# A change to a kernel

A Trainium2 kernel in raw Bass for eight cores. Each change is traced through the code before it is run; then its result is given, and at the end why.

## The inputs

The reference program's inputs, by name, type and shape, before any split over the cores:

~~~text
L0_attn_a_x: float32 [8, 512, 128]
L0_attn_a_qkv_w: float32 [384, 128]
L0_attn_a_qkv_b: float32 [384]
L0_attn_a_proj_w: float32 [128, 128]
L0_attn_a_proj_b: float32 [128]
L0_attn_b_Wq: float32 [16, 128, 64]
L0_attn_b_Wk: float32 [16, 128, 64]
L0_attn_b_Wv: float32 [16, 128, 64]
L0_attn_b_Wo: float32 [16, 64, 128]
L0_attn_b_bq: float32 [16, 64]
L0_attn_b_bk: float32 [16, 64]
L0_attn_b_bv: float32 [16, 64]
L0_attn_b_bo: float32 [128]
L0_ffn_ln_gamma: float32 [128]
L0_ffn_ln_beta: float32 [128]
L0_ffn_fc1_q: int32 [128, 512]
L0_ffn_fc1_scales: float32 [1, 512]
L0_ffn_fc1_bias: float32 [512]
L0_ffn_fc2_q: int32 [512, 128]
L0_ffn_fc2_scales: float32 [4, 128]
L0_ffn_fc2_bias: float32 [128]
~~~

## The kernel

This version passes the check below. Parts that the changes do not touch are left out, as marked.

~~~python
from contextlib import ExitStack
import numpy as np
import concourse.bass as bass
from concourse import mybir
F32 = mybir.dt.float32
F32R = mybir.dt.float32r
BF16 = mybir.dt.bfloat16
I32 = mybir.dt.int32
ALU = mybir.AluOpType
ACT = mybir.ActivationFunctionType
AX = mybir.AxisListType
CORES = 8
P = 128
D = 128
B, N = 8, 512
TT = N // P
EPS = 1e-5
HA, DA = 16, 8
HL = HA // CORES
NG = 4
GP = 4
BPG = GP // HL
ROWS = N // (P // DA)
TOK = P // DA
UNITS = NG * GP * TT
AHEAD = 20
HB, DB = 16, 64
NP = HB // 2
# ... lines 29 to 34 left out
SCALE_B = float(DB) ** -0.5
MASKED = -1e30
R = range(2)
# ... lines 38 to 41 left out
def columns(widths, name):
    names = list(widths)
    start = sum(widths[n] for n in names[:names.index(name)])
    return slice(start, start + widths[name])
# ... lines 46 to 48 left out
def tiles_of(c):
    return slice(c, TT, FU)
class FeedForward:
    def __init__(self, nc, ctx, spent, banks, out_banks):
# ... lines 53 to 70 left out
        self.Y = [x.rearrange("p (f n) -> p f n", f=FT) for x in cut(HB * DB, FT * NU)]
        sem = lambda n: ctx.enter_context(nc.semaphore(f"f_{n}"))
# ... lines 73 to 100 left out
    def count(self, layer, c, of=1, k=None):
        return (layer * FU + c) * of + (of if k is None else k)
def program(nc, d, out):
    with ExitStack() as ctx:
        sb = lambda n, s, t: ctx.enter_context(nc.sbuf_tensor(n, s, t))
        sem = lambda n: ctx.enter_context(nc.semaphore(n))
        bank = [ctx.enter_context(nc.psum_tensor(f"bank{k}", [P, N], F32)) for k in range(8)]
# ... lines 108 to 117 left out
        RAW = sb("b_raw", [P, HB * DB + NP * 2 * P], F32)
        WV = RAW[:, 0:HB * DB]
        WQK = RAW[:, HB * DB:].rearrange("p (j q n) -> p j q n", j=NP, q=2)
# ... lines 121 to 125 left out
        WVH = sb("b_wv_hi", [P, HB * DB], F32R)
        WVL = sb("b_wv_lo", [P, HB * DB], F32R)
        WH = sb("b_wqk_hi", [P, NP, 2, P], F32R)
        WL = sb("b_wqk_lo", [P, NP, 2, P], F32R)
# ... lines 130 to 132 left out
        MINUS_HALF = sb("minus_half", [P, TT * BPG], F32)
# ... lines 134 to 141 left out
        XN0 = sb("a_xn", [P, BPG, TT, P], F32)
        XT0 = sb("a_xt", [P, BPG, N], F32)
        ROT0 = sb("a_rotated", [P, N], F32)
        LESS0 = sb("a_minus_hi", [P, N], F32)
        SEL = sb("a_select", [P, 2 * P], F32R)
        PARTS0 = sb("a_rotated_parts", [P, 2, N], F32R)
        VT = sb("a_v_turned", [BPG * 32, N], F32)
        VS = [sb(f"a_v_stack{g}", [P, TT, GP, 32], F32) for g in range(NG)]
        NMW = [sb(f"a_neg_max{r}", [P, TT, P], F32) for r in R]
        PR = [sb(f"a_probs{kt}", [P, GP, N], F32) for kt in range(TT)]
        OT = sb("a_o_t", [P, N], F32)
        RDA = sb("a_recip_den", [P, TT, GP], F32)
        OX = sb("a_o_rows", [ROWS, GP, TOK, DA], F32)
        OCT = sb("a_o_cols", [P, N], F32)
        MH = DB
        XTH = sb("b_xt_hi", [P, N], F32R)
        XTL = sb("b_xt_lo", [P, N], F32R)
        Q1 = [sb(f"b_q1_{r}", [P, 2, N], F32R) for r in R]
        K1 = [sb(f"b_k1_{r}", [P, 2, N], F32R) for r in R]
        Q2 = [sb(f"b_q2_{r}", [P, 2, N], F32R) for r in R]
        K2 = [sb(f"b_k2_{r}", [P, 2, N], F32R) for r in R]
        GATHER = sb("b_gather_den", [P, 2, 32], F32)
        SPREAD = sb("b_spread_den", [P, TT, P], F32)
        EYE = sb("b_eye", [P, P], BF16)
        MQ = sb("b_mask_q", [P, 2, P], BF16)
        NM = [sb(f"b_neg_max{r}", [P, TT, 2], F32) for r in R]
        RDC = [sb(f"b_recip_den{r}", [P, P], F32) for r in R]
        XN = [XN0[:], PR[3][:, 0:2, :].rearrange("p b (t d) -> p b t d", t=TT)]
        XT = [XT0[:], PR[3][:, 2:4, :]]
        ROT = [ROT0[:], PR[2][:, 0, :]]
        LESS = [LESS0[:], PR[2][:, 1, :]]
# ... lines 173 to 182 stand in the diff
        Z = [PR[2][:, r, :] for r in R]
        RD = [PR[2][:, 2 + r, :] for r in R]
        VB = XA[:].rearrange("p b t d -> p (b t d)").rearrange("p (t e) -> p t e", t=TT)
        pM, pS, pO, pX = [bank[0], bank[1], bank[6]], bank[2:4], bank[4], bank[5]
        pT = [bank[2:4], bank[2:4], [bank[7], bank[7]], [bank[7], bank[7]]]
        pQK = [bank[4], bank[2], bank[7], bank[7]]
        pV = [bank[4], bank[3], bank[7], bank[7]]
        pSel = [(bank[7], bank[5]), (bank[2], bank[4]), (bank[7], bank[7]), (bank[7], bank[7])]
        SET = [0, 1, 0, 0]
        BEFORE = [-1, -1, 0, 2]
        bM, bA, bB, bZ, bO, bT = bank[0:2], bank[2:4], bank[4], bank[5], bank[6], bank[7]
        first_in = sem("first_in")
        wide_in = sem("wide_in")
        later_in = sem("later_in")
        ffn_w_in = sem("ffn_w_in")
        b_w_in = sem("b_w_in")
        arrived = [sem(f"xa_in{k}") for k in range(NG + 1)]
        xa_in = [arrived[k] for k in (0, 1, 2, 2, 3, 3, 4, 4)]
        x_in = sem("x_in")
        pool_set = sem("pool_set")
        v_set = sem("v_set")
# ... lines 204 to 210 left out
        x_biased = sem("x_biased")
        masks_set = sem("masks_set")
        wqk_ready = sem("wqk_ready")
        a_stats_done = sem("a_stats_done")
        a_mv_done = sem("a_mv_done")
        a_var_done = sem("a_var_done")
        a_neg_done = sem("a_neg_done")
        a_rstd_done = sem("a_rstd_done")
        xn_ready = sem("a_xn_ready")
        xn_by_pool = sem("a_xn_by_pool")
        xt_turned = sem("a_xt_turned")
        xt_copied = sem("a_xt_copied")
        qk_done = sem("a_qk_done")
        v_done = sem("a_v_done")
        rot_done = sem("a_rot_done")
        v_ready = sem("a_v_ready")
        vt_copied = sem("a_vt_copied")
        v_turned = sem("a_v_turned")
        hi_done = sem("a_hi_done")
        lo_done = sem("a_lo_done")
        sel_copied = sem("a_sel_copied")
# ... lines 232 to 239 stand in the diff
        max_added = sem("a_max_added")
        s_filled = sem("a_s_filled")
        exp_done = sem("a_exp_done")
        pv_done = sem("a_pv_done")
        ot_copied = sem("a_ot_copied")
        o_turned = sem("a_o_turned")
        o_recip = sem("a_o_recip")
        o_done = sem("a_o_done")
        oc_turned = sem("a_oc_turned")
        oc_copied = sem("a_oc_copied")
        q_mm = sem("b_q_mm")
        k_mm = sem("b_k_mm")
        b_hi = sem("b_hi")
        b_lo = sem("b_lo")
        copied = [sem(f"b_copied{r}") for r in R]
        stacks_set = sem("b_stacks_set")
        rows_picked = sem("b_rows_picked")
        sm_filled = sem("b_sm_filled")
        sm_reduced = sem("b_sm_reduced")
        nm_turned = sem("b_nm_turned")
        max_in = sem("b_max_in")
# ... lines 261 to 268 left out
        rd_copied = [sem(f"b_rd_copied{r}") for r in R]
# ... lines 270 to 274 left out
        pairs = [(bank[7], bank[6]), (bank[0], bank[1])]
        RD_STEP = 16 * 2 * TT
        def hi_count(i, qk, h):
            before = 3 * h if i == 0 else (1 + qk) * h + 2 * qk
            return 6 * i + before + (1 + (2 * qk if i == 0 else qk))
        F = FeedForward(nc, ctx, RAW, pairs, (bank[4], bank[2]))
        v_banks = [[pairs[0], pairs[0]], [(bZ, bB), (bZ, bO)]]
        block = ctx.enter_context(nc.Block())
        STEPS = {
            "turn_x0": {2: -10, 3: 7}, "turn_x1": {2: -9, 3: 9}, "project": {2: -7, 3: 11}, "rotate": {2: -6, 3: 12},
            "project_v": {0: -19, 1: -13, 2: -5, 3: 13}, "turn_v": {0: -17, 1: -11, 2: -3, 3: 15},
            "values": {0: -16, 1: -10, 2: -2, 3: 15},
            "select_q": {1: -16, 2: 0, 3: 17}, "select_k": {1: -14, 2: 4, 3: 19},
        }
        LAST_STATISTICS = -AHEAD + 4
        LAST_STEP = UNITS + 9
        POOL_FROM = 3
        FILL = {UNITS + 3: 6, UNITS + 5: 10, UNITS + 7: 6}
        FFN_STEP = 41
        def unit_at(k, stage):
            return next((u for u, step in STEPS[stage].items() if step == k), None)
# ... lines 296 to 301 stand in the diff
            return (*bM, bT if i == 0 else bZ)[part]
        def projected_b(i, qk):
            return bA[qk] if i == 0 else bO if (i, qk) == (1, 0) else bM[qk]
        @block.sync
        def _(sp):
            def load_batches(b, n):
# ... lines 308 to 322 stand in the diff
            def spread_recip(i):
                r = i % 2
                sp.wait_ge(recip_done, i + 1)
                wait(sp, z_done, i - 1)
                for h in R:
                    for t in range(TT):
                        row = 32 * t + 16 * h
                        sp.dma_start(RD[r][h * DB:(h + 1) * DB, t * P:(t + 1) * P],
                                     RDC[r][row:row + 1, :].unsqueeze(1).broadcast_to([1, DB, P])).then_inc(rd_copied[r], 16)
            load_batches(0, 1)
            load_batches(1, 1)
            sp.dma_start(C1[:], d["first"]).then_inc(first_in, 16)
            load_batches(2, 2)
            load_batches(4, 2)
            sp.dma_start(CW[:], d["wide"].partition_broadcast(P)).then_inc(wide_in, 16)
            load_batches(6, 2)
            sp.dma_start(X[:], d["x_own"].rearrange("(t p) d -> p t d", p=P)).then_inc(x_in, 16)
            sp.dma_start(C2[:], d["later"]).then_inc(later_in, 16)
            sp.dma_start(Q1W[:], d["fc1_q"]).then_inc(ffn_w_in, 16)
            sp.dma_start(Q2W[:], d["fc2_q"].rearrange("(f p) n -> p f n", p=P)).then_inc(ffn_w_in, 16)
# ... lines 343 to 350 stand in the diff
                if i >= 2:
                    spread_recip(i - 2)
            for c in range(FU):
                sp.wait_ge(F.x_new, F.count(1, c))
                sp.dma_start(out.rearrange("(t p) d -> p t d", p=P)[:, tiles_of(c), :], X[:, tiles_of(c), :])\
                    .then_inc(stored, 16)
            sp.wait_ge(stored, 16 * FU)
        @block.gpsimd
        def _(pool):
            def low_1():
                pool.wait_ge(hi_done, 2)
                hi, lo = PARTS[SET[1]]
                nc.gpsimd.tensor_tensor(lo, ROT[SET[1]], hi.bitcast(F32), ALU.subtract).then_inc(lo_done, 1)
            def root(b):
                pool.wait_ge(a_var_done, b + 1)
                nc.gpsimd.tensor_tensor(a_rstd[:, b], a_ve[:, b], MINUS_HALF[:, 0:TT], ALU.pow).then_inc(a_rstd_done, 1)
            def norm(u, batches=range(BPG)):
                b = slice(u * BPG + batches[0], (u + 1) * BPG)
                nc.gpsimd.tensor_scalar(a_neg_mean[:, b], a_mv[:, b, :, 0], -1.0, None, ALU.mult).then_inc(a_neg_done, 1)
                pool.wait_ge(a_neg_done, u)
                pool.wait_ge(a_rstd_done, BPG * (u + 1))
                for bl in batches:
                    b = u * BPG + bl
                    if u > 1:
                        pool.wait_ge(xt_turned, BEFORE[u] * BPG + bl + 1)
                    for t in range(TT):
# ... lines 377 to 386 stand in the diff
                for _ in w.shape[2:]:
                    zero = zero.unsqueeze(2)
                zero = zero.broadcast_to(list(w.shape))
                nc.gpsimd.tensor_tensor(hi, w, zero, ALU.add).then_inc(w_step, 1)
                pool.wait_ge(w_step, n)
                nc.gpsimd.tensor_tensor(lo, w, hi.bitcast(F32), ALU.subtract).then_inc(done, 1)
            split.steps = 0
            def ffn_weights():
                pool.wait_ge(ffn_w_in, 32)
                pool.wait_ge(wide_in, 16)
                nc.gpsimd.tensor_scalar(W1[:], Q1W[:], -128.0, None, ALU.add).then_inc(w_step, 1)
                nc.gpsimd.tensor_scalar(W2[:], Q2W[:], -128.0, None, ALU.add).then_inc(w_step, 1)
                nc.gpsimd.tensor_scalar(B2H[:], wide("b2"), 0.5, None, ALU.mult).then_inc(ffn_ready, 1)
                split.steps += 2
                pool.wait_ge(w_step, split.steps)
                nc.gpsimd.tensor_tensor(W1[:], W1[:], wide("fc1_s"), ALU.mult).then_inc(w_step, 1)
                split.steps += 1
                nc.gpsimd.tensor_tensor(W2[:], W2[:], wide("fc2_s").rearrange("p (f n) -> p f n", f=FT), ALU.mult)\
                    .then_inc(ffn_ready, 1)
                pool.wait_ge(w_step, split.steps)
                split(W1[:], W1H[:], W1L[:], ffn_ready)
            def value_weights():
                pool.wait_ge(b_w_in, 48)
                split(WV[:], WVH[:], WVL[:], wv_ready)
            def query_weights_hi(j):
                zero = ZERO[:].unsqueeze(2).unsqueeze(3).broadcast_to([P, 2, 2, P])
                nc.gpsimd.tensor_tensor(WH[:, j:j + 2], WQK[:, j:j + 2], zero, ALU.add).then_inc(w_step, 1)
# ... lines 414 to 420 stand in the diff
                pool.wait_ge(later_in, 16)
                for j in range(NP):
                    last = nc.gpsimd.tensor_copy(BVW[:, j, :], later("bv")[:, j:j + 1].broadcast_to([P, P]))
                last.then_inc(bias_wide, 1)
            def bias_x():
                pool.wait_ge(x_in, 16)
                pool.wait_ge(wide_in, 16)
                nc.gpsimd.tensor_tensor(X[:], X[:], wide("bp").unsqueeze(1).broadcast_to([P, TT, P]), ALU.add)\
                    .then_inc(x_biased, 1)
            def masks():
                nc.gpsimd.memset(MQ[:], MASKED).then_inc(masks_set, 1)
                nc.gpsimd.memset(SPREAD[:], 1.0).then_inc(masks_set, 1)
                nc.gpsimd.memset(GATHER[:], 0.0).then_inc(masks_set, 1)
                nc.gpsimd.memset(EYE[:], 1.0).then_inc(masks_set, 1)
                pool.wait_ge(masks_set, 4)
                nc.gpsimd.affine_select(out=MQ[:], in_=MQ[:], compare_op=ALU.is_gt, fill=0.0, base=0,
                                        pattern=[[0, 2], [1, P]], channel_multiplier=-1).then_inc(masks_set, 1)
                nc.gpsimd.affine_select(out=EYE[:], in_=EYE[:], compare_op=ALU.is_equal, fill=0.0, base=0,
                                        pattern=[[-1, P]], channel_multiplier=1).then_inc(masks_set, 1)
                nc.gpsimd.affine_select(out=SPREAD[:].rearrange("p t (h c) -> p t h c", h=2),
                                        in_=SPREAD[:].rearrange("p t (h c) -> p t h c", h=2),
                                        compare_op=ALU.is_equal, fill=0.0, base=0,
                                        pattern=[[-32, TT], [-16, 2], [0, DB]], channel_multiplier=1)\
# ... lines 444 to 469 left out
                    PB[h].rearrange("p (a n) -> p a n", n=P)[:, 0:TT:TT - 1, :]
                nc.gpsimd.affine_select(out=blocks, in_=blocks, compare_op=ALU.is_ge, fill=0.0, base=0,
                                        pattern=[[0, 2], [1, P]], channel_multiplier=-1).then_inc(probs_masked, 1)
            def den_first(i, h):
                pool.wait_ge(probs_masked, i * 4 + h * 2 + 1)
                wait(pool, den_done, i)
                nc.gpsimd.tensor_tensor(DS[h][:], PA[h][:, 0, P:N], PA[h][:, 1, 0:N - P], ALU.add).then_inc(den_step, 1)
            def den_rest(i, h):
                pool.wait_ge(probs_masked, i * 4 + h * 2 + 2)
                for k in range(2):
                    pool.wait_ge(den_step, i * 6 + h * 3 + k + 1)
                    cols = slice(P + k * P, N - P)
                    nc.gpsimd.tensor_tensor(DS[h][:, cols], DS[h][:, cols], PB[h][:, k * 3 * P:k * 2 * P + 2 * P],
                                            ALU.add).then_inc(den_step, 1)
            nc.gpsimd.memset(MINUS_HALF[:], -0.5).then_inc(pool_set, 1)
            nc.gpsimd.memset(ZERO[:], 0.0).then_inc(pool_set, 1)
            for r in R:
                nc.gpsimd.memset(NMW[r][:], 0.0).then_inc(nm_set, 1)
            for g in range(NG):
                nc.gpsimd.memset(VS[g][:], 0.0).then_inc(v_set, 1)
            pool.wait_ge(v_set, NG)
# ... lines 491 to 509 stand in the diff
            for j in range(0, NP, 2):
                query_weights_hi(j)
            spread_bias()
            masks()
            roots(0, 0)
            residual(0, 0)
            for j in range(0, NP, 2):
                query_weights_lo(j)
            roots(0, 1)
            residual(0, 1)
            root3(0, 0)
            bias_out(0, 0)
            root3(0, 1)
            bias_out(0, 1)
            for i in range(NP - 1):
                for h in R:
                    mask_probs(i, h, 0)
                    den_first(i, h)
                    mask_probs(i, h, 1)
                    den_rest(i, h)
            for h in R:
# ... lines 531 to 537 left out
        def _(pe):
            def turn_x(u, bl):
                if (b := u * BPG + bl) < POOL_FROM:
# ... lines 541 to 543 left out
                if u == 1 or u > 1 and bl == 1:
                    pe.wait_ge(xt_copied, bl + 1 if u == 1 else u * BPG + 1)
                elif u > 1:
                    pe.wait_ge(stacked, 2 * u if u == 3 else 1)
# ... lines 548 to 550 left out
            def project(u):
                pe.wait_ge(xt_copied, BPG * (u + 1))
                for rot in range(2):
                    for bl in range(BPG):
                        k = (rot * BPG + bl) * 32
# ... lines 556 to 558 left out
            def project_v(u):
                pe.wait_ge(rot_done, u + 1)
                for bl in range(BPG):
                    last = nc.tensor.matmul(pV[u][32 * bl:32 * bl + 32, :], first("wv"), XT[SET[u]][:, bl, :],
                                            start=True, stop=True)
                last.then_inc(v_done, 1)
            def turn_v(u):
                pe.wait_ge(vt_copied, u + 1)
                w = BPG * 32
                for t in range(TT):
                    last = nc.tensor.transpose(pV[u][:, t * w:(t + 1) * w], VT[:, t * P:(t + 1) * P], IDENT[0:w, 0:w])
                last.then_inc(v_turned, 1)
            def select(u, qk):
                pe.wait_ge(hi_done, u + 1)
                pe.wait_ge(lo_done, u + 1)
                pe.wait_ge(sel_copied, 1)
                if u == 1 and qk == 1:
                    pe.wait_ge(v_ready, 1)
                elif u > 1 and qk == 0:
                    pe.wait_ge(v_ready, u + 1)
                elif u > 1:
                    pe.wait_ge(stacked, 2 * u + 1)
                rows = SEL[:, qk * P:(qk + 1) * P]
                for part in range(2):
                    last = nc.tensor.matmul(pSel[u][qk][:], rows, PARTS[SET[u]][part],
# ... lines 584 to 600 stand in the diff
                    nc.tensor.matmul(to[:, 0:2 * P], SEL[:, 0:P], SEL[:], start=True, stop=True)
            def warm_up(n):
                pe.wait_ge(nm_set, 2)
                for _ in range(n):
                    nc.tensor.matmul(pM[2][:, 0:P], NMW[0][:, 0, :], NMW[0][:, 0, :], start=True, stop=True)
            def turn_max(g):
                pe.wait_ge(max_reduced, (g + 1) * GP * TT)
                wait(pe, max_added, g)
                wait(pe, oc_copied, g - 1)
                for qt in range(TT):
                    last = nc.tensor.transpose(pX[:, qt * P:(qt + 1) * P], NMW[g % 2][:, qt, :], IDENT)
                last.then_inc(max_turned, 1)
            def score_unit(n):
                g, kt, p = n // (GP * TT), n // GP % TT, n % GP
                pe.wait_ge(max_added, g + 1)
                if n < 2:
                    pe.wait_ge(stacked, 4)
                    pe.wait_ge(v_ready, 2)
                if n < UNITS - GP * TT + 2:
                    wait(pe, exp_done, n - 1)
                elif n < UNITS - GP * TT + 4:
# ... lines 622 to 629 stand in the diff
                if kt == 0:
                    pe.wait_ge(v_ready, g + 1)
                    wait(pe, ot_copied, g)
                for p in range(GP):
                    last = nc.tensor.matmul(pO[32 * p:32 * p + 32, :], VS[g][:, kt, p, :], PR[kt][:, p, :],
                                            start=(kt == 0), stop=(kt == TT - 1), skip_group_check=True)
                last.then_inc(pv_done, 1)
            def turn_out(g, half):
                if half == 0:
                    pe.wait_ge(ot_copied, g + 1)
                    pe.wait_ge(max_added, min(g + 2, NG))
                    wait(pe, oc_copied, g)
                for j in range(half * TOK // 2, (half + 1) * TOK // 2):
                    m, k = 32 * (j % 4), j // 4
                    tokens = OT[:, j % TT * P + k:(j % TT + 1) * P:TOK // TT]
                    last = nc.tensor.matmul(pX[m:m + 32, k * 36:(k + 1) * 36], tokens, first("sel_out"),
                                            start=True, stop=True)
                last.then_inc(o_turned, 1)
            def turn_rows(g):
                pe.wait_ge(o_done, g + 1)
                for p in range(GP):
                    bl, hl = divmod(p, HL)
                    at = (hl * BPG + bl) * ROWS
# ... lines 653 to 655 left out
            def project_out(c):
                a, _ = F.banks[c]
                pe.wait_ge(oc_copied, NG // FU * (c + 1))
# ... lines 659 to 661 left out
                else:
                    pe.wait_ge(exp_done, UNITS)
# ... lines 664 to 668 left out
            def turn_h(layer, c):
                _, b = F.banks[c]
                pe.wait_ge(F.h_ready, F.count(layer, c))
                if layer == 0:
                    pe.wait_ge(max_reduced, UNITS)
# ... lines 674 to 676 left out
            def fc1_tiles(c, part):
                return [(slice((2 * part + k) * P, (2 * part + k + 1) * P), F.banks[c][part][:, k * NU:(k + 1) * NU])
# ... lines 679 to 704 left out
            def values(layer, c, k):
# ... lines 706 to 708 left out
                xt = slice(t * P, (t + 1) * P)
                for half in range(2):
                    to = v_banks[c][k][half][:]
                    w = slice(half * N, (half + 1) * N)
# ... lines 713 to 721 left out
            def sum_bias(j):
                pe.wait_ge(bias_wide, 1)
                pe.wait_ge(b_w_in, 48)
                pe.wait_ge(stacked, 2 * NG)
                nc.tensor.matmul(bank[7][:, 0:P], BVW[:, j, :], WO[:, j, :], start=(j == 0), stop=(j == NP - 1))\
                    .then_inc(bias_sum, 1)
            def project_b(i, qk):
# ... lines 729 to 736 left out
                nc.tensor.matmul(to, WL[:, i, qk, :], XTH[:], start=False, stop=False)
# ... lines 738 to 740 left out
            def smax_unit(i, h, part):
# ... lines 742 to 757 left out
                for qt, keys in ((0, to[:, 0:256]), (1, to[:, 256:512])) if part == 0 else \
                        ((part + 1, to[:, 0:(part + 2) * P]),):
                    nc.tensor.matmul(keys, Q1[r][:, h, qt * P:(qt + 1) * P], K1[r][:, h, 0:max(256, (qt + 1) * P)],
                                     start=(part > 0 or qt == 0), stop=False, skip_group_check=True)
# ... lines 762 to 764 left out
                else:
                    last = nc.tensor.matmul(keys[:, qt * P:(qt + 1) * P], EYE[:], MQ[:, 0, :], start=False, stop=True,
                                            skip_group_check=True)
                last.then_inc(sm_filled, 1)
            def turn_max_b(i):
# ... lines 770 to 773 left out
                for qt in range(TT):
                    last = nc.tensor.transpose(bT[0:2, qt * P:(qt + 1) * P], NM[i % 2][:, qt, :], IDENT)
                last.then_inc(nm_turned, 1)
            def scores_b(i, h, part):
# ... lines 778 to 785 left out
                for kt in (2 * part, 2 * part + 1):
                    q0 = min(kt * P, 256)
                    n = N - q0
                    to = bA[kt][:, 0:n] if part == 0 else bB[:, (kt - 2) * 256:(kt - 2) * 256 + n]
                    keys = slice(kt * P, (kt + 1) * P)
                    nc.tensor.matmul(to, K1[r][:, h, keys], Q1[r][:, h, q0:N], start=(kt < 3), stop=False,
                                     skip_group_check=True)
                    last = nc.tensor.matmul(to, K2[r][:, h, keys], Q2[r][:, h, q0:N], start=False, stop=True,
                                            skip_group_check=True)
                last.then_inc(st_filled, 1)
            def pv_b(i, kt):
                pe.wait_ge(probs_masked, i * 4 + (3 if kt < 2 else 4))
                if kt == 0:
                    wait(pe, z_copied, i)
                for h in R:
                    probs = PA[h][:, kt, 0:N - kt * P] if kt < 2 else \
                        PB[h][:, (kt - 2) * 256 + (kt - 2) * P:(kt - 1) * 256]
                    v = VB[:, kt, (2 * i + h) * DB:(2 * i + h + 1) * DB]
                    last = nc.tensor.matmul(bZ[h * DB:(h + 1) * DB, kt * P:N], v, probs,
                                            start=(kt == 0), stop=(kt == TT - 1), skip_group_check=True)
                last.then_inc(b_pv, 1)
            def denominators(i):
# ... lines 808 to 811 left out
                for h in R:
# ... lines 813 to 831 left out
            keep_busy(4, pM[2])
            turn_x(0, 0)
            keep_busy(2, pM[2])
            turn_x(0, 1)
            keep_busy(4, pM[2])
            project(0)
            keep_busy(8, pM[2])
# ... lines 839 to 843 left out
            for k in range(-AHEAD, LAST_STEP):
                if k + AHEAD < UNITS:
# ... lines 846 to 848 left out
                if 0 <= k < UNITS:
                    score_unit(k)
                if (u := unit_at(k, "turn_x0")) is not None:
                    turn_x(u, 0)
                if (u := unit_at(k, "turn_x1")) is not None:
                    turn_x(u, 1)
                if (u := unit_at(k, "project")) is not None:
                    project(u)
                for qk in range(2):
                    if (u := unit_at(k, ("select_q", "select_k")[qk])) is not None:
                        select(u, qk)
                if (u := unit_at(k, "project_v")) is not None:
                    project_v(u)
                if (u := unit_at(k, "turn_v")) is not None:
                    turn_v(u)
                if (g := at_step(k, -3)) is not None:
                    turn_max(g)
                for kt in range(TT):
                    if (g := at_step(k, 6 + 4 * kt)) is not None:
                        pv(g, kt)
                for half in range(2):
                    if (g := at_step(k, 20 + half)) is not None:
                        turn_out(g, half)
                if (g := at_step(k, 23)) is not None:
# ... lines 873 to 905 left out
            pe.wait_ge(stacks_set, 2)
# ... lines 907 to 914 left out
            for i in range(NP):
# ... lines 916 to 943 left out
                for kt in range(TT):
                    pv_b(i, kt)
# ... lines 946 to 965 left out
        def _(act):
            def copy_xt(u, bl):
                act.wait_ge(xt_turned, u * BPG + bl + 1)
# ... lines 969 to 971 left out
            def copy_vt(u):
                act.wait_ge(v_done, u + 1)
                wait(act, v_turned, u)
                nc.scalar.activation(VT[:], pV[u][0:BPG * 32, :], ACT.Identity, bias=first("bv")[0:BPG * 32])\
# ... lines 976 to 980 left out
            def less(u, qk):
                act.wait_ge(sel_done, 2 * u + qk + 1)
                wait(act, stacked, 2 * u if qk == 0 else 2 * u + 1)
# ... lines 984 to 986 left out
            def exp_unit(n):
                g, kt, p = n // (GP * TT), n // GP % TT, n % GP
                act.wait_ge(s_filled, n + 1)
                wait(act, pv_done, (g - 1) * TT + kt + 1)
                nc.scalar.activation(PR[kt][:, p, :], score_bank(n)[:], ACT.Exp, scale=SCALE_A).then_inc(exp_done, 1)
# ... lines 992 to 995 left out
            def copy_rows(g):
                act.wait_ge(oc_turned, g + 1)
                w = BPG * ROWS
# ... lines 999 to 1027 left out
            def high_b(i, qk, heads=R):
# ... lines 1029 to 1032 left out
                for h in heads:
                    for half in range(1 + qk):
                        nc.scalar.activation(dst[r][half * DB:(half + 1) * DB, h, :], projected_b(i, qk)[h * DB:(h + 1) * DB, :],
                                             ACT.Identity, bias=later(bias)[0:DB, 2 * i + h:2 * i + h + 1])\
                            .then_inc(b_hi, 1)
            def max_rows(i):
                act.wait_ge(nm_turned, i + 1)
                act.wait_ge(stacks_set, 2)
                wait(act, st_filled, 4 * (i - 1))
                both = bT[0:2, :].rearrange("p (o n) -> p o n", o=1).to_broadcast([2, 2, N])
                nc.scalar.activation(Q2[i % 2][MH:MH + 2], both, ACT.Copy).then_inc(max_in, 1)
            def exp_b(i, h, part):
                act.wait_ge(st_filled, i * 4 + h * 2 + part + 1)
                if part == 0:
                    wait(act, b_pv, 4 * i)
                    wait(act, den_done, i)
                    for kt in range(2):
                        n = N - kt * P
                        last = nc.scalar.activation(PA[h][:, kt, 0:n], bA[kt][:, 0:n], ACT.Exp, scale=SCALE_B)
# ... lines 1052 to 1073 left out
            for k in range(-AHEAD, LAST_STEP):
                if 0 <= k < UNITS:
                    exp_unit(k)
                if (u := unit_at(k, "turn_x0")) is not None:
                    copy_xt(u, 0)
                if (u := unit_at(k, "turn_x1")) is not None:
                    copy_xt(u, 1)
                if (u := unit_at(k, "rotate")) is not None:
                    high(u)
                if (u := unit_at(k, "project_v")) is not None:
                    copy_vt(u)
                for qk in range(2):
                    if (u := unit_at(k, ("select_q", "select_k")[qk])) is not None:
                        less(u, qk)
                if (g := at_step(k, 18)) is not None:
                    copy_out(g)
                if (g := at_step(k, 24)) is not None:
# ... lines 1091 to 1093 left out
                if k == UNITS + 3:
# ... lines 1095 to 1104 left out
            act.wait_ge(s_filled, UNITS)
            for h in R:
# ... lines 1107 to 1135 left out
        def _(dve):
# ... lines 1137 to 1150 left out
            def norm_a(b):
                u, bl = divmod(b, BPG)
# ... lines 1153 to 1155 left out
                                                   a_rstd[:, b, t:t + 1], ALU.subtract, ALU.mult)
                last.then_inc(xn_ready, 1)
            def rotate(u):
                dve.wait_ge(qk_done, u + 1)
                wait(dve, hi_done, BEFORE[u] + 1)
                nc.vector.scalar_tensor_tensor(ROT[SET[u]], pQK[u][:], first("bqk"), first("rot"), ALU.add, ALU.mult)\
                    .then_inc(rot_done, 1)
            def low(u):
                dve.wait_ge(hi_done, u + 1)
                hi, lo = PARTS[SET[u]]
                nc.vector.tensor_tensor(lo, ROT[SET[u]], hi.bitcast(F32), ALU.subtract)\
                    .then_inc(lo_done, 1)
            def values_a(u):
                dve.wait_ge(v_turned, u + 1)
                dve.wait_ge(v_set, 2 * NG)
                src = pV[u][:, 0:TT * BPG * 32].rearrange("p (t b c) -> p t b c", t=TT, b=BPG)[:, :, :, 0:HL * DA]
                for bl in range(BPG):
                    last = nc.vector.tensor_copy(VS[u][:, :, bl * HL:(bl + 1) * HL, 0:DA],
                                                 src[:, :, bl].rearrange("p t (h d) -> p t h d", h=HL))
                last.then_inc(v_ready, 1)
            def stack(u, qk):
# ... lines 1177 to 1185 stand in the diff
                    .then_inc(max_reduced, 1)
            def add_max(g):
                dve.wait_ge(max_turned, g + 1)
                nc.vector.tensor_tensor(QS[g][:], pX[:], QS[g][:].bitcast(F32), ALU.add).then_inc(max_added, 1)
            def finish(g):
                dve.wait_ge(o_turned, 2 * g + 2)
                o = pX[:, 0:4 * 36].rearrange("p (k c) -> p k c", k=4)
                nc.vector.reciprocal(RDA[:], o[:, :, 32:36]).then_inc(o_recip, 1)
                dve.wait_ge(o_recip, g + 1)
                wait(dve, oc_turned, g)
                for m in range(4):
                    part = slice(32 * m, 32 * m + 32)
                    dst = OX[:, :, m:TOK:4, :].rearrange("r h k d -> r k h d")
                    last = nc.vector.tensor_tensor(dst, o[part, :, 0:32].rearrange("p k (h d) -> p k h d", h=GP),
                                                   RDA[part].unsqueeze(3).broadcast_to([32, 4, GP, DA]), ALU.mult)
                last.then_inc(o_done, 1)
            def x_middle(c):
                a, _ = F.banks[c]
                dve.wait_ge(F.projected, F.count(0, c))
                dve.wait_ge(x_biased, 1)
                nc.vector.tensor_tensor(X[:, tiles_of(c), :], a[:, 0:NU].rearrange("p (t n) -> p t n", t=TU),
# ... lines 1207 to 1238 left out
                dve.wait_ge(F.rstd_done, F.count(layer, c, 2))
                normalize(F.XN, F.mv, F.rstd[c][:, 0, :], c).then_inc(F.xn_ready, 1)
            def split_h(layer, c):
                dve.wait_ge(F.ht_copied, F.count(layer, c, 2))
                nc.vector.tensor_tensor(F.HTL[c][:], F.HT[c][:], F.HTH[c][:].bitcast(F32), ALU.subtract)\
                    .then_inc(F.ht_lo, 1)
            def x_final(layer, c):
                dve.wait_ge(F.fc2_done, F.count(layer, c))
                dve.wait_ge(F.xr_ready, F.count(layer, c))
                nc.vector.scalar_tensor_tensor(X[:, tiles_of(c), :], F.out_banks[c][:, 0:NU].rearrange("p (t n) -> p t n", t=TU),
                                               0.5, F.XR[c][:], ALU.mult, ALU.add).then_inc(F.x_new, 1)
            def norm3(layer, c):
                dve.wait_ge(F.rstd3_done, F.count(layer, c))
                normalize(F.XN3, F.mv3, F.rstd3[c], c).then_inc(F.xn3_ready, 1)
            def turn_lo(layer, c):
                _, b = F.banks[c]
                dve.wait_ge(F.xt_hi, F.count(layer, c))
                cut = lambda tensor: tensor[:].rearrange("p (t n) -> p t n", t=TT)[:, tiles_of(c), :]
                nc.vector.tensor_tensor(cut(XTL), b[:, 0:NU].rearrange("p (t n) -> p t n", t=TU),
                                        cut(XTH).bitcast(F32), ALU.subtract).then_inc(F.xt_lo, 1)
            def total_bias():
# ... lines 1260 to 1268 stand in the diff
                for r in R:
                    for h in R:
                        last = nc.vector.tensor_copy(K2[r][MH:MH + 2, h, :],
                                                     IDENT[MH:MH + 2, MH + h:MH + h + 1].to_broadcast([2, N]))
                last.then_inc(rows_picked, 1)
            def low_b(i, qk, heads=R):
                r = i % 2
                for h in heads:
                    dve.wait_ge(b_hi, hi_count(i, qk, h))
                    hi, bias = ((Q1, "bq"), (K1, "bk"))[qk]
                    dst = Q1[r][DB:2 * DB, h, :] if qk == 0 else K2[r][0:DB, h, :]
                    nc.vector.scalar_tensor_tensor(dst, projected_b(i, qk)[h * DB:(h + 1) * DB, :],
                                                   later(bias)[0:DB, 2 * i + h:2 * i + h + 1],
                                                   hi[r][0:DB, h, :].bitcast(F32), ALU.add, ALU.subtract)\
                        .then_inc(b_lo, 1)
            def reduce_b(i, h, part):
                r = i % 2
                dve.wait_ge(sm_filled, i * 6 + h * 3 + part + 1)
                if h == 0 and part == 0:
                    wait(dve, nm_turned, i - 1)
                src = max_bank(i, part)
# ... lines 1290 to 1305 left out
            def den_rest(i, h):
                dve.wait_ge(probs_masked, i * 4 + h * 2 + 2)
                for k in range(2):
                    dve.wait_ge(den_step, i * 6 + h * 3 + k + 1)
                    cols = slice(P + k * P, N - P)
# ... lines 1311 to 1339 left out
            stack(0, 0)
            for t in range(TT):
                tile_statistics(5, t)
            stack(0, 1)
            batch_variance(5)
            rotate(1)
            for k in range(-AHEAD, LAST_STEP):
                if k + AHEAD < UNITS:
                    reduce_unit(k + AHEAD)
                if 0 <= (t := k - LAST_STATISTICS) < BPG * TT:
                    tile_statistics(B - BPG + t // TT, t % TT)
                    if t % TT == TT - 1:
                        batch_variance(B - BPG + t // TT)
                if (u := unit_at(k, "rotate")) is not None:
                    rotate(u)
                if (u := unit_at(k, "values")) is not None:
                    values_a(u)
                if (u := unit_at(k - 1, "rotate")) is not None:
                    low(u)
                for qk in range(2):
                    if (u := unit_at(k - 1, ("select_q", "select_k")[qk])) is not None:
                        stack(u, qk)
                if (g := at_step(k, -3)) is not None:
                    add_max(g)
                if (g := at_step(k, 21)) is not None:
                    finish(g)
                if k == FFN_STEP + 3:
                    x_middle(0)
                    unit_statistics(0, F.stats, F.stats_done)
                    statistics(0, 0)
                if k == FFN_STEP + 8:
                    norm_h(0, 0)
                    norm_x(0, 0)
                if k == FFN_STEP + 12:
                    split_h(0, 0)
# ... lines 1375 to 1384 stand in the diff
            norm_h(0, 1)
            norm_x(0, 1)
            x_final(0, 0)
            split_h(0, 1)
            statistics3(0, 0)
            norm3(0, 0)
            x_final(0, 1)
            statistics3(0, 1)
            turn_lo(0, 0)
            norm3(0, 1)
            turn_lo(0, 1)
            for h in R:
                low_b(0, 0, [h])
                if h == 0:
                    low_b(0, 1, [h])
            for h in R:
                for part in range(3):
                    reduce_b(0, h, part)
            low_b(0, 1, [1])
            for i in range(NP):
                nxt = i + 1 < NP
# ... lines 1406 to 1411 left out
                for h in R:
# ... lines 1413 to 1417 left out
            for h in R:
# ... lines 1419 to 1438 left out
def shape_constants():
# ... lines 1440 to 1447 left out
    rot = np.concatenate([np.tile(cos, (2 * HL * BPG, 1)), np.tile(sin, (2 * HL * BPG, 1))], 0).astype(np.float32)
# ... lines 1449 to 1451 left out
    out = np.zeros((P, GP * DA + GP), np.float32)
    for p in range(GP):
# ... lines 1454 to 1464 left out
        out[32 * p + DA, GP * DA + p] = 1.0
    return {"rot": rot, "sel_q": sel[0], "sel_k": sel[1], "mask_q": mask[0], "mask_k": mask[1], "ones_k": ones,
            "sel_out": out, "ident": np.eye(P, dtype=np.float32)}
def lay_out(i):
    c = np.ascontiguousarray
    shared = {
# ... lines 1471 to 1473 left out
        "wqk_b": c(np.stack([i["L0_attn_b_Wq"].transpose(1, 0, 2).reshape(D, NP, P),
                             i["L0_attn_b_Wk"].transpose(1, 0, 2).reshape(D, NP, P)], 2)),
        "wv_b": c(i["L0_attn_b_Wv"].transpose(1, 0, 2).reshape(D, HB * DB)),
        "wo": c(i["L0_attn_b_Wo"].reshape(HB * DB, D)),
    }
    tall = lambda a: np.concatenate([a, np.zeros((P - a.shape[0], a.shape[1]), a.dtype)], 0)
    parts = {
        "wp": i["L0_attn_a_proj_w"].T,
        "gb": np.stack([i["L0_ffn_ln_gamma"], i["L0_ffn_ln_beta"]], 1),
# ... lines 1483 to 1491 left out
    cores = []
    for core in range(CORES):
        own = slice(core * HL, (core + 1) * HL)
        w_own, b_own = w[:2, own], b[:2, own]
        turned = np.roll(np.arange(DA), DA // 2)
        wqk = np.stack([w_own, w_own[:, :, turned]]).reshape(2 * 2 * HL * DA, D).T
        bqk = np.stack([np.broadcast_to(x.reshape(-1), (BPG, 2 * HL * DA)) for x in (b_own, b_own[:, :, turned])])
# ... lines 1499 to 1502 left out
        rows = {"bp": i["L0_attn_a_proj_b"], "b2": i["L0_ffn_fc2_bias"],
                "bo": i["L0_attn_b_bo"], "fc1_s": i["L0_ffn_fc1_scales"].reshape(-1),
                "fc2_s": i["L0_ffn_fc2_scales"].reshape(-1)}
        cores.append(shared | {
            "x_own": c(i["L0_attn_a_x"][core]),
            "first": c(np.concatenate([parts[n] for n in FIRST], 1)),
            "wide": c(np.concatenate([rows[n] for n in WIDE])),
        })
    return cores
def kernel(**inputs):
# ... lines 1513 to 1515 left out
    cores = lay_out({name: np.asarray(a) for name, a in inputs.items()})
# ... lines 1517 to 1522 left out
    return np.stack([r.results[core]["out"] for core in range(CORES)])
~~~

## The check

Each version is built for the chip and then run in the instruction-level simulator with its race detector on. The run must end, and the outputs must be finite and agree with the reference within bounds. A version can fail by a data race, a semaphore race, a deadlock, NaN or inf, wrong values, a read of memory that it has not written, or a refusal by the build. The simulator fills memory that was never written with NaN and refuses most reads of bytes that still belong to an earlier tile.

## Change 1, to the kernel above

~~~diff
--- before.py
+++ after.py
@@ -173,10 +173,6 @@
         PARTS = [(PARTS0[:, 0, :], PARTS0[:, 1, :]), (XTH[:], XTL[:])]
         QS = [Q1[g // 2][:, g % 2, :] for g in range(NG)]
         KS = [K1[g // 2][:, g % 2, :] for g in range(NG)]
-        KP = [[Q2[p // 2][:, p % 2, :] for p in range(GP)],
-              [K2[p // 2][:, p % 2, :] for p in range(GP)],
-              [WL[:, 2 * p:2 * p + 2].rearrange("p j q n -> p (j q n)") for p in range(GP)]]
-        KP.append(KP[0])
         PA = [PR[h][:, 0:2, :] for h in R]
         PB = [PR[h][:, 2, :] for h in R]
         DS = [PR[h][:, 3, 0:N - P] for h in R]
@@ -232,8 +228,6 @@
         sel_done = sem("a_sel_done")
         less_done = sem("a_less_done")
         stacked = sem("a_stacked")
-        pairs_set = sem("a_pairs_set")
-        pairs_in = sem("a_pairs_in")
         max_filled = sem("a_max_filled")
         max_reduced = sem("a_max_reduced")
         max_turned = sem("a_max_turned")
@@ -296,6 +290,8 @@
         def at_step(k, offset):
             g, rest = divmod(k - offset, GP * TT)
             return g if rest == 0 and 0 <= g < NG else None
+        def max_place(n):
+            return n // (GP * TT), (n + 2) % GP, n // GP % TT
         def score_bank(n):
             return pS[n % 2] if n < UNITS - GP * TT else (*pS, *pM[0:2])[n % 4]
         def max_bank(i, part):
@@ -308,15 +304,6 @@
                 src = d["x_all"][b:b + n].rearrange("b (p t) d -> p b (t d)", t=TT)
                 dst = XA[:, b:b + n].rearrange("p b t d -> p b (t d)")
                 sp.dma_start(dst, src).then_inc(xa_in[b], 16)
-            def copy_pairs(g):
-                sp.wait_ge(stacked, 2 * g + 2)
-                if g < 3:
-                    sp.wait_ge(pairs_set, g + 1)
-                else:
-                    sp.wait_ge(s_filled, GP * TT)
-                for p in range(GP):
-                    rows = slice(32 * p, 32 * p + 32)
-                    sp.dma_start(KP[g][p][rows].bitcast(F32), KS[g][rows].bitcast(F32)).then_inc(pairs_in, 16)
             def copy_high(i):
                 sp.wait_ge(b_hi, hi_count(i, 0, 1))
                 sp.dma_start(Q2[i % 2][0:DB].bitcast(F32), Q1[i % 2][0:DB].bitcast(F32)).then_inc(copied[i % 2], 16)
@@ -343,8 +330,6 @@
             sp.dma_start(WV[:], d["wv_b"]).then_inc(b_w_in, 16)
             sp.dma_start(WO[:], d["wo"].rearrange("(j r) n -> r j n", r=P)).then_inc(b_w_in, 16)
             sp.dma_start(WQK[:], d["wqk_b"]).then_inc(b_w_in, 16)
-            for g in range(NG):
-                copy_pairs(g)
             sp.wait_ge(stacks_set, 2)
             for i in range(NP):
                 copy_high(i)
@@ -377,10 +362,10 @@
                         last = nc.gpsimd.tensor_scalar(XN[SET[u]][:, bl, t, :], XA[:, b, t, :], a_neg_mean[:, b, t:t + 1],
                                                        a_rstd[:, b, t:t + 1], ALU.add, ALU.mult)
                     last.then_inc(xn_by_pool, 1)
-            def pairs_zero(g):
-                for p in range(GP):
-                    last = nc.gpsimd.memset(KP[g][p].bitcast(F32), 0.0)
-                last.then_inc(pairs_set, 1)
+            def zero_rows(stack):
+                for r in R:
+                    last = nc.gpsimd.memset(stack[r][:].bitcast(F32), 0.0)
+                last.then_inc(stacks_set, 1)
             def split(w, hi, lo, done):
                 n = split.steps = split.steps + 1
                 zero = ZERO[:]
@@ -414,7 +399,6 @@
             def query_weights_lo(j):
                 split.steps += 1
                 pool.wait_ge(w_step, split.steps)
-                pool.wait_ge(s_filled, 3 * GP * TT)
                 nc.gpsimd.tensor_tensor(WL[:, j:j + 2], WQK[:, j:j + 2], WH[:, j:j + 2].bitcast(F32), ALU.subtract)\
                     .then_inc(wqk_ready, 1)
             def spread_bias():
@@ -491,19 +475,20 @@
             for g in range(NG):
                 nc.gpsimd.memset(VS[g][:, :, :, DA:DA + 1], 1.0).then_inc(v_set, 1)
             pool.wait_ge(pool_set, 2)
-            for b in range(2 * BPG):
+            for b in range(BPG):
+                root(b)
+            zero_rows(K2)
+            zero_rows(Q2)
+            for b in range(BPG, 2 * BPG):
                 root(b)
             norm(1, range(1, BPG))
-            pairs_zero(0)
             for b in range(2 * BPG, 3 * BPG):
                 root(b)
             low_1()
             norm(2)
-            pairs_zero(1)
             bias_x()
             for b in range(3 * BPG, B):
                 root(b)
-            pairs_zero(2)
             norm(3)
             ffn_weights()
             value_weights()
@@ -584,17 +569,12 @@
                                             start=(part == 0), stop=(part == 1))
                 last.then_inc(sel_done, 1)
             def max_unit(n):
-                g, p, qt = n // (GP * TT), n // TT % GP, n % TT
+                g, p, qt = max_place(n)
                 wait(pe, max_reduced, n - 2)
-                tokens = slice(qt * P, (qt + 1) * P)
-                if n < 6:
-                    pe.wait_ge(stacked, 2)
-                    rows = slice(32 * p, 32 * p + 32)
-                    q, k = QS[g][rows, tokens], KS[g][rows, :]
-                else:
-                    pe.wait_ge(pairs_in, 16 * GP * (g + 1))
-                    q, k = QS[g][:, tokens], KP[g][p]
-                nc.tensor.matmul(pM[n % 3][:], q, k, start=True, stop=True).then_inc(max_filled, 1)
+                pe.wait_ge(stacked, 2 * g + 2)
+                rows = slice(32 * p, 32 * p + 32)
+                nc.tensor.matmul(pM[n % 3][:], QS[g][rows, qt * P:(qt + 1) * P], KS[g][rows, :], start=True, stop=True)\
+                    .then_inc(max_filled, 1)
             def keep_busy(n, to):
                 pe.wait_ge(sel_copied, 1)
                 for _ in range(n):
@@ -622,8 +602,8 @@
                     pe.wait_ge(max_reduced, UNITS)
                 else:
                     pe.wait_ge(exp_done, n - 3)
-                pe.wait_ge(pairs_in, 16 * GP * (g + 1))
-                nc.tensor.matmul(score_bank(n)[:], KP[g][p][:, kt * P:(kt + 1) * P], QS[g], start=True, stop=True)\
+                rows = slice(32 * p, 32 * p + 32)
+                nc.tensor.matmul(score_bank(n)[:], KS[g][rows, kt * P:(kt + 1) * P], QS[g][rows, :], start=True, stop=True)\
                     .then_inc(s_filled, 1)
             def pv(g, kt):
                 pe.wait_ge(exp_done, (g * TT + kt + 1) * GP)
@@ -1177,9 +1157,9 @@
                 dve.wait_ge(less_done, 2 * u + qk + 1)
                 nc.vector.tensor_tensor((QS, KS)[qk][u][:], pSel[u][qk][:], LESS[SET[u]], ALU.add).then_inc(stacked, 1)
             def reduce_unit(n):
-                g, p, qt = n // (GP * TT), n // TT % GP, n % TT
+                g, p, qt = max_place(n)
                 dve.wait_ge(max_filled, n + 1)
-                if p == 0 and qt == 0:
+                if n % (GP * TT) == 0:
                     wait(dve, max_turned, g - 1)
                     dve.wait_ge(nm_set, 2)
                 nc.vector.tensor_reduce(NMW[g % 2][:, qt, 32 * p:32 * p + 1], pM[n % 3][:], AX.X, ALU.max, negate=True)\
@@ -1260,9 +1240,6 @@
                 dve.wait_ge(bias_sum, NP)
                 dve.wait_ge(wide_in, 16)
                 nc.vector.tensor_tensor(BOV[:], bank[7][:, 0:P], wide("bo"), ALU.add).then_inc(bias_total, 1)
-            def zero_rows(stack):
-                dve.wait_ge(s_filled, 2 * GP * TT if stack is K2 else UNITS)
-                nc.vector.memset(stack[1][DB:].bitcast(F32), 0.0).then_inc(stacks_set, 1)
             def pick_rows():
                 dve.wait_ge(stacks_set, 1)
                 dve.wait_ge(first_in, 16)
@@ -1375,10 +1352,7 @@
                 if k == FFN_STEP + 1:
                     total_bias()
                 if k == FFN_STEP + 14:
-                    zero_rows(K2)
                     pick_rows()
-                if k == UNITS + 2:
-                    zero_rows(Q2)
             x_middle(1)
             unit_statistics(1, F.stats, F.stats_done)
             statistics(0, 1)
~~~

### Trace

**Step 1. Hunks in order.**
- 173: the `KP` list is removed. It aliased Q2, K2 and WL as zero-padded copies of the K rows.
- 232: semaphores `pairs_set` and `pairs_in` go.
- 296: new `max_place(n)`, an index map.
- 308 and 343: SP's `copy_pairs` and its loop go. That removes waits on `stacked`, `pairs_set` and `s_filled`.
- 377: Pool's `pairs_zero` becomes `zero_rows(stack)`, which increments `stacks_set`.
- 414: `query_weights_lo` loses its wait on `s_filled`.
- 491: Pool order changes; K2 and Q2 are zeroed after two roots, and three `pairs_zero` calls go.
- 584: `max_unit` always reads 32 rows of QS and KS and waits on `stacked`.
- 622: `score_unit` reads 32 rows of KS and QS and drops `pairs_in`.
- 1177: `reduce_unit` uses `max_place`.
- 1260 and 1375: DVE's `zero_rows` and its two calls go.

**Step 2. Does the new index map cover every block?** `max_place(n)` gives g = n//16, p = (n+2)%4, qt = n//4%4.
- n=0: (0,2,0). n=1: (0,3,0). n=2: (0,0,0). n=3: (0,1,0). n=4: (0,2,1).
- n=37: (2,3,1). n=63: (3,1,3).

Each 16-unit group meets all 16 pairs of p and qt. PE and DVE call the same function, so bank `pM[n % 3]` holds what `NMW[g % 2][:, qt, 32 * p:32 * p + 1]` expects. The NMW reuse guard was at p=0, qt=0, which would now be n=2. It is rewritten as `n % (GP * TT) == 0`, the first write of the group. At n=32 it waits for `max_turned` g-1 = 1, so group 0's turn is finished before NMW[0] is rewritten.

**Step 3. Is the 32-row product the same number?** `score_unit` multiplied KP[g][p], zero outside rows 32p..32p+31, by all of QS[g]. The other rows contributed zero. Now both operands are `rows = slice(32 * p, 32 * p + 32)`, with identical nonzero terms. The negative maximum comes from NMW column 32p, so the transpose puts it in row 32p of pX, and `add_max` adds it to QS row 32p, inside the slice. Values agree. All 128 rows of QS and KS are written by `stack` from `pSel[u][qk][:]`, so no unwritten byte is read.

**Step 4. Are the operands legal?** Lhs is [32,128] and rhs [32,512], F32R, at start partitions 0, 32, 64 or 96, with output 512 fp32 in one bank. Formerly n<6 reached only p=0 and 1. Are starts 64 and 96 allowed? The Trainium skill's "TensorE: Matmul & The Clock Gate" gives row positions 0/32/64/96 matching the operand start. Both operands share the start, and the output starts at 0. That is legal.

**Step 5. Can different row tiles meet in one PSUM bank?** "PSUM — Partial Sum Buffer" warns that matmuls from different row tiles into one bank and quadrant collide.
- Max units: n uses bank n%3 of (0,1,6). Unit 3 (p=1) follows unit 0 (p=2) in bank 0, but `wait(pe, max_reduced, n - 2)` waits for 1, so unit 0 was finished and read.
- Scores: n=2 reuses bank 2 from n=0 and waits for `exp_done` 1. n=30 uses bank 2 and waits for 29, so unit 28 is evacuated.
- Late scores: n=50 takes bank 0 and waits for `max_reduced` UNITS. n=51 takes bank 1 under the same branch. From 52 the wait is n-3, so n=54 waits for 51, which covers unit 50 in bank 0.
- At step k, score k has p=k%4 and max unit k+20 has p=(k+2)%4. They are concurrent row tiles, with banks 2/3 against 0/1/6. By k=50 no max units remain, the last being at k=43.
- `keep_busy` into pM[2] uses all 128 rows and so overlaps every row group. It cannot run beside max unit 2 as a disjoint row tile.

**Step 6. Who orders KS and QS before their readers?** `max_unit` waits for `stacked` 2g+2. For g=0, stack(0,0) and stack(0,1) precede the DVE loop. For g=1, unit 16 runs at k=-4; select_k is at -14 and its stack at -13. For g=2, unit 32 at k=12 against stack at 5. For g=3, unit 48 at k=28 against stack at 20. The increments all lie earlier in DVE order than the reductions needed, so no cycle forms.
Scores of group g come after that group's max units in PE order and also wait for `max_added` g+1, which covers the modified QS. `add_max(g)` follows `turn_max(g)`, which waits for `max_reduced` 16(g+1), so no max matmul still reads QS.

**Step 7. Are K1 and Q1 overwritten too early, now that scores read KS directly?** K1 is next written by `high_b`. ACT carries `act.wait_ge(s_filled, UNITS)` before its final part. `project_b` also follows every score on PE, and matmuls complete in program order. The wait lines inside `high_b` are left out, but `low_b` waits for `b_hi`. K1 and Q1 are protected.

**Step 8. Are Q2 and K2 zero where phase B needs it?** Pool zeroes all of both entries of K2, then of Q2. Each call increments `stacks_set` once, on its last memset. Pool cores are not barriers to each other, but each serves its queue in order, so completion of the second memset on all cores includes the first.
`pick_rows` waits for `stacks_set` 1, which only K2's increment can reach, as Q2's is later on the same strict queue. `low_b` follows on DVE. `max_rows`, SP's `copy_high` and PE wait for 2. No phase-A reader of Q2 or K2 is printed now. Total is 2, as before.

**Step 9. Is WL free?** KP[2] was its only printed earlier use, so the dropped `s_filled` wait protected nothing else visible. The `w_step` wait for WH stays, and `wqk_ready` counts are unchanged. The Pool calls `roots(0, 1)` and `residual(0, 1)` now lack that transitive wait; their bodies are left out. They concern FFN unit 1, whose input comes after its projection.

**Step 10. Do lost transitive waits expose other banks?** Bank 5 is pSel[0][1] and then pX; `turn_max(0)` follows max units that waited for `stacked` 2. Bank 2 and bank 4 served select(1); score n<2 keeps `pe.wait_ge(stacked, 4)`, and pv(0) comes later. `turn_x` into bank 7 keeps its own `stacked` waits. These close.

**Step 11. Does moving Pool's memsets stall anyone?** They have no waits and sit between root(1) and root(2). `norm(1)` needs `a_rstd_done` 4, given by roots 0..3 ahead of it. This costs only delay.

**Step 12. Weighing.** No fault was found. The riskiest new access is the score matmul reading KS and QS slices by row tile beside max matmuls. The `stacked` wait of 2g+2, the `max_added` wait and the distinct banks close it. Residual risk lies in left-out lines that might have leaned on the removed waits. The forecast is that the version passes.

Verdict before the run: it passes the check (chance of passing: 86 in 100).

### Result

The version passed the check.

## Why change 1 passed

A near version failed with a data race:

~~~text
RaceCondition: Serialization hazard (Pool instruction with Q7 core 4 writing SBUF partitions 64-79 then Pool instruction with Q7 core 0 writing SBUF partitions 64-79): the earlier instruction is Pool instruction #19 and engine Pool is only synchronized with Pool instructions through #12 when the current instruction issues; two Q7 cores both reading, or both writing, the same 16 SBUF partitions at the same time can corrupt data and hang the Pool engine (seen on trn2 hardware). Make the Pool engine wait for the earlier instruction's completion before it issues the current one.
Earlier instruction:
[cut]
~~~

From that version to this one:

~~~diff
--- before.py
+++ after.py
@@ -365,5 +365,5 @@
             def zero_rows(stack):
                 for r in R:
-                    last = nc.gpsimd.memset(stack[r][DB:].bitcast(F32), 0.0)
+                    last = nc.gpsimd.memset(stack[r][:].bitcast(F32), 0.0)
                 last.then_inc(stacks_set, 1)
             def split(w, hi, lo, done):
~~~

The easiest break was in moving the zeroing to Pool among its full-height instructions. `zero_rows(K2)` comes right after two `root(b)` calls, whose only printed wait is on `a_var_done`. Nothing printed there makes Pool wait for its own preceding `pow`. What keeps it right is `last = nc.gpsimd.memset(stack[r][:].bitcast(F32), 0.0)`. The operand starts at partition 0 and spans 128, so core 4 serves partitions 64-79 here, as it does in its full-height neighbours. One core takes its instructions in order.

The near version wrote `stack[r][DB:]`, starting at partition 64. Cores are counted from the operand's start, so core 0 took partitions 64-79. The message reports exactly that: core 4 writing 64-79 in Pool instruction #19, then core 0 writing them, with Pool synchronized only through #12. The earlier instruction is likely a `pow` of `root`; the message as shown does not name it. The deciding rule comes from the message and the settled core counting: two cores must not both write the same 16 partitions unordered, even at different bytes. The other moves hold: `max_place` is shared by producer and consumer, and reused PSUM banks wait on their readers.

The trace in hindsight. The forecast was right. Step 8 came nearest to the decision: it found that each core "serves its queue in order" and applied this to the memset completions and `stacks_set`. It never asked which core serves which partitions beside the preceding `root` writes, so the hazard of the near version stayed untested. Steps 2, 5 and 6 recount correctly, including `max_place(37)` as (2,3,1) and unit 54 waiting for 51. Steps 7 and 9 rested partly on left-out bodies, `high_b`, `roots` and `residual`; the pass settles those doubts for the simulator only. Behaviour on a chip is not run.

To carry over. When a memset or other compute work moves to Pool, compare each operand's start partition with its unsynchronized Pool neighbours: a different start gives the same 16 partitions to another Q7 core, even where the bytes are disjoint.
